# A change to a kernel

A Trainium2 kernel in Tile. Each change is traced through the code before it is run; then its result is given, and at the end why.

## The inputs

From the reference program:

~~~python
kernel_name = 'mk_vit_tower_d2_tok_img256_9cb0e7'
~~~

The reference program's inputs, by name, type and shape:

~~~text
x: float32 [4, 3, 224, 224]
L0_tok_ln1_g: float32 [192]
L0_tok_ln1_b: float32 [192]
L0_tok_W1: float32 [192, 256]
L0_tok_b1: float32 [256]
L0_tok_ln2_g: float32 [256]
L0_tok_ln2_b: float32 [256]
L0_tok_Wp1: float32 [256, 256]
L0_tok_bp1: float32 [256]
L0_tok_lnp_g: float32 [256]
L0_tok_lnp_b: float32 [256]
L0_tok_Wp2: float32 [256, 256]
L0_tok_bp2: float32 [256]
L0_attn_gamma: float32 [256]
L0_attn_beta: float32 [256]
L0_attn_Wq: float32 [256, 256]
L0_attn_Wk: float32 [256, 256]
L0_attn_Wv: float32 [256, 256]
L0_attn_Wg: float32 [256, 256]
L0_attn_bg: float32 [256]
L0_attn_Wo: float32 [256, 256]
L0_attn_bo: float32 [256]
L0_ffn_router_w1: float32 [256, 128]
L0_ffn_router_b1: float32 [128]
L0_ffn_router_w2: float32 [128, 6]
L0_ffn_router_b2: float32 [6]
L0_ffn_expert_w1: float32 [6, 256, 256]
L0_ffn_expert_b1: float32 [6, 256]
L0_ffn_expert_w2: float32 [6, 256, 256]
L0_ffn_expert_b2: float32 [6, 256]
L0_ffn_expert_w3: float32 [6, 256, 256]
L0_ffn_expert_b3: float32 [6, 256]
L1_attn_W_qkv: float32 [256, 768]
L1_attn_b_qkv: float32 [768]
L1_attn_W_out: float32 [256, 256]
L1_attn_b_out: float32 [256]
L1_ffn_sW1: float32 [256, 256]
L1_ffn_sb1: float32 [256]
L1_ffn_sW2: float32 [256, 128]
L1_ffn_sb2: float32 [128]
L1_ffn_sW3: float32 [128, 256]
L1_ffn_sb3: float32 [256]
L1_ffn_eW1: float32 [4, 256, 128]
L1_ffn_eb1: float32 [4, 128]
L1_ffn_eW2: float32 [4, 128, 64]
L1_ffn_eb2: float32 [4, 64]
L1_ffn_eW3: float32 [4, 64, 256]
L1_ffn_eb3: float32 [4, 256]
L1_ffn_gW: float32 [256, 4]
L1_ffn_gb: float32 [4]
~~~

## The kernel

This version passes the check below. Parts that the changes do not touch are left out, as marked.

~~~python
import math
from contextlib import ExitStack
import concourse.bass as bass
import concourse.tile as tile
from concourse import mybir
from concourse.masks import make_identity
from concourse._compat import with_exitstack
F32 = mybir.dt.float32
I32 = mybir.dt.int32
AF = mybir.ActivationFunctionType
ALU = mybir.AluOpType
AX = mybir.AxisListType
P = 128
TT = 128
NI = 4
TPI = 6
HP = 28
SEQ = HP * HP
LEFT = SEQ - TPI * TT
NT = NI * TPI + 1
LT = NT - 1
QP = NI * HP
TOK = NI * SEQ
# ... lines 24 to 29 left out
GT = 4
# ... lines 31 to 33 left out
HALF = SEQ // 2
# ... lines 35 to 41 left out
NEARLY = -(-(2 * 2 * TPI * TT - E0 * (BLK - 1)) // BLK)
# ... lines 43 to 50 left out
def tile_vit_tower(ctx: ExitStack, tc: tile.TileContext, a: dict, out: bass.AP):
    nc = tc.nc
    const = ctx.enter_context(tc.tile_pool(name="const", bufs=1))
    res = ctx.enter_context(tc.tile_pool(name="res", bufs=1))
    small = ctx.enter_context(tc.tile_pool(name="small", bufs=3))
# ... lines 56 to 58 left out
    psum_s = ctx.enter_context(tc.tile_pool(name="psum_s", bufs=1, space=bass.MemoryType.PSUM))
# ... lines 60 to 68 left out
    def bias_relu(dst, src, bias):
        turn[0] += 1
        if turn[0] % 3:
            nc.scalar.activation(dst, src, AF.Relu, bias=bias)
        else:
            nc.vector.tensor_scalar(dst, src, bias, 0.0, ALU.add, ALU.max)
# ... lines 75 to 78 left out
    zero = const.tile([P, 1], F32, tag="zero", name="zero")
    nc.vector.memset(zero, 0.0)
    ones = const.tile([P, 1], F32, tag="ones", name="ones")
    nc.vector.memset(ones, 1.0)
# ... lines 83 to 94 left out
    before = const.tile([TT, TT], F32, tag="before", name="before")
# ... lines 96 to 99 left out
    live = const.tile([P, 1], F32, tag="live", name="live")
    nc.gpsimd.memset(live, 0.0)
    ofimage = const.tile([P, NI], F32, tag="ofimage", name="ofimage")
    nc.gpsimd.memset(ofimage, 0.0)
    for b in range(NI):
# ... lines 105 to 108 left out
    def want(key, src, n, width=P):
        rows[key] = sum(k for _, k, _ in plan)
# ... lines 111 to 122 left out
    nrows = sum(k for _, k, _ in plan)
# ... lines 124 to 171 left out
    for b in range(NI):
# ... lines 173 to 197 left out
    def ln_stats(src, n, twice=False):
        st = small.tile([TT, GT, 6], F32, tag="st", name="st")
        mv = small.tile([TT, GT, 2], F32, tag="mv", name="mv")
# ... lines 201 to 203 left out
        r = small.tile([TT, GT], F32, tag="rstd", name="rstd")
        nc.scalar.activation(r[:, :n], mv[:, :n, 1], AF.Sqrt, bias=eps[:TT])
        nc.vector.reciprocal(r[:, :n], r[:, :n])
        if twice:
            v2 = small.tile([TT, GT], F32, tag="v2", name="v2")
            nc.vector.tensor_tensor(v2[:, :n], r[:, :n], r[:, :n], ALU.mult)
            nc.vector.tensor_tensor(v2[:, :n], v2[:, :n], mv[:, :n, 1], ALU.mult)
            nc.scalar.activation(v2[:, :n], v2[:, :n], AF.Sqrt, bias=eps[:TT])
# ... lines 212 to 238 left out
    def mm_rows(tiles, xT, w, name, chunks=2):
        pm = ps_tile(name)[:TT].rearrange("p (t d) -> p t d", t=2)
        for i, t in enumerate(tiles):
# ... lines 242 to 248 left out
    def halves(tiles):
        return [tiles[i : i + 2] for i in range(0, len(tiles), 2)]
# ... lines 251 to 256 left out
    def left(x):
        return x.rearrange("p (b n) -> p b n", b=NI)[:, :, TPI * TT :]
    def left_of(x):
        return x.rearrange("p (b n) -> p b n", b=NI)[:, :, :LEFT]
# ... lines 261 to 263 left out
    pL = tokp.tile([P, 2, NI, SEG], F32, tag="pL", name="pL")
# ... lines 265 to 358 left out
    def patch_stds(k):
# ... lines 360 to 368 left out
        nc.scalar.activation(
# ... lines 370 to 372 left out
            v, AF.Sqrt, bias=eps[:QP], scale=1.0 / PD,
# ... lines 374 to 444 left out
    def pixels(c, t):
        if t == LT:
            return pL[:, c].rearrange("p b n -> p (b n)")
        n0 = t // TPI * SEQ + t % TPI * TT
        return pTf[:, c, n0 : n0 + TT]
    def first_rows(g):
        for _ in first_steps(g):
            pass
    def first_steps(g):
        tiles = turns[g]
        n = len(tiles)
        y = tokp.tile([TT, GT, D], F32, tag="y", name="y", bufs=2)
        st = small.tile([TT, GT, 6], F32, tag="st", name="st")
        mv = small.tile([TT, GT, 2], F32, tag="mv", name="mv")
# ... lines 459 to 467 left out
        r = small.tile([TT, GT], F32, tag="rstd", name="rstd")[:, :n]
        nc.vector.tensor_tensor(r, mv[:, :n, 0], mv[:, :n, 0], ALU.mult)
        nc.vector.tensor_tensor(r, r, mv[:, :n, 1], ALU.add)
        nc.scalar.activation(r, r, AF.Sqrt, bias=zero[:TT])
        nc.vector.reciprocal(r, r)
        yield
        st = small.tile([TT, GT, 6], F32, tag="st", name="st")
        mv = small.tile([TT, GT, 2], F32, tag="mv", name="mv")
# ... lines 476 to 481 left out
        yield
        r = small.tile([TT, GT], F32, tag="rstd", name="rstd")[:, :n]
        nc.scalar.activation(r, mv[:, :n, 1], AF.Sqrt, bias=eps[:TT])
# ... lines 485 to 492 left out
    def turned_rows(g):
# ... lines 494 to 496 left out
        def put(c, pt):
            nc.scalar.activation(
                xT[:, c, : n * TT], pt, AF.Silu, scale=col("lnp_g", c), bias=col("lnp_b", c)
# ... lines 500 to 510 left out
    def last_rows(g):
        sT = third.pop(g)
        tiles = turns[g]
        for two in halves(range(len(tiles))):
            nc.vector.tensor_tensor(
                some(h, [tiles[j] for j in two]),
                mm_rows(two, lambda c, j: sT[:, c, cut(j, 1)], Wp2, "pwp2"),
                over(bp2, len(two)), ALU.add,
# ... lines 519 to 521 left out
        tiles = groups[g]
        return ln_stats(lambda j: h[:, tiles[j], :], len(tiles), twice=True)
    def second_rows(g, stats):
        mv, r = stats
        xn = xns[g] = tokw.tile([TT, GT, D], F32, tag="xn", name="xn", bufs=3)
        for j, t in enumerate(groups[g]):
# ... lines 528 to 538 left out
    with tc.manual_schedule(engines=by_hand):
        steps = first_steps(n - 1)
        next(steps)
        third[n - 2] = turned_rows(n - 2)
        next(steps)
        last_rows(n - 3)
        for _ in steps:
            pass
# ... lines 547 to 552 left out
    def top2(lg, n, E, w):
        def b(x):
            return x.unsqueeze(2).to_broadcast([TT, n, E])
        def t3(tag, e=E):
            return small.tile([TT, GT, e], F32, tag=f"{tag}{E}", name=tag)[:, :n, :]
        def t2(tag):
            return small.tile([TT, GT], F32, tag=tag, name=tag)[:, :n]
# ... lines 560 to 606 left out
    def layer1_weights():
# ... lines 608 to 612 left out
                    pt[:, k, c * P : (c + 1) * P],
                    Wqkv[:, c, 2 * D + k * P : 2 * D + (k + 1) * P], ident,
                )
        bvs = w1p.tile([P, 2, P], F32, tag="bvs", name="bvs")
        for k in range(2):
            nc.vector.tensor_copy(bvs[:, k, :], col("bv", k).to_broadcast([P, P]))
        nc.vector.tensor_copy(WvT, pt)
        yield
        Wvo = w1p.tile([P, 2, D], F32, tag="Wvo", name="Wvo")
        for c in range(2):
            pw = ps_tile("pwvo")[:, :D]
            for k in range(2):
                nc.tensor.matmul(
                    pw, WvT[:, k, c * P : (c + 1) * P], Wout[:, k, :],
                    start=(k == 0), stop=(k == 1),
                )
            nc.scalar.copy(Wvo[:, c, :], pw)
        yield
        bvo = w1p.tile([P, D], F32, tag="bvo", name="bvo")
        pw = ps_tile("pbvo")[:, :D]
        for k in range(2):
            nc.tensor.matmul(pw, bvs[:, k, :], Wout[:, k, :], start=(k == 0), stop=(k == 1))
        nc.vector.tensor_copy(bvo, pw)
        bres = bout
        nc.vector.tensor_tensor(bres, bout, bvo[:TT], ALU.add)
        lw.extend((Wvo, bvo, bres))
        yield
    scale = REP / math.sqrt(CHEAD) / math.sqrt(REP * SEQ)
    keys = layer0.enter_context(tc.tile_pool(name="keys", bufs=1, reuse_waits="tile"))
    kq = keys.tile([P, 2 * TOK + 4 * SEQ], F32, tag="kq", name="kq")
    kT = kq[:, : 2 * TOK].rearrange("p (c n) -> p c n", c=2)
    qT2 = kq[:, 2 * TOK :].rearrange("p (s c n) -> p s c n", s=2, c=2)
    att = ctx.enter_context(ExitStack())
# ... lines 646 to 651 stand in the diff
    scatters = []
    def q_mm(s, o):
        if s >= NI:
            return
        pqs[s, o] = [
            mm_t(
                HALF, Wq, slice(o * P, (o + 1) * P),
                lambda c: mT[:, c, s * SEQ + i * HALF :][:, :HALF], "pq",
            )
            for i in range(2)
        ]
    def q_copy(s, o):
        if s >= NI:
            return
        if o == 0:
            qTs[s] = qT2[:, s % 2]
        for i, pq in enumerate(pqs.pop((s, o))):
            nc.scalar.copy(qTs[s][:, o, i * HALF : (i + 1) * HALF], pq)
    def gate_mm(s, o):
        pgs[s, o] = [
            mm_t(
                HALF, Wg, slice(o * P, (o + 1) * P),
                lambda c: mT[:, c, s * SEQ + i * HALF :][:, :HALF], "pg",
            )
            for i in range(2)
        ]
    def gate_act(s, o):
        gate = gates[s, o] = attr.tile([P, SEQ], F32, tag="gate", name="gate")
        for i, pg in enumerate(pgs.pop((s, o))):
            nc.scalar.activation(
                gate[:, i * HALF : (i + 1) * HALF], pg, AF.Tanh, bias=bgh[:, o : o + 1], scale=0.5
            )
    def products(s, o, ts=range(NI)):
        if s >= NI:
            return
        if s not in atts:
            atts[s] = small.tile([P, 2, NI], F32, tag="part", name="part")
        for t in ts:
            prod = attm.tile([P, SEQ], F32, tag="prod", name="prod")
            nc.vector.scalar_tensor_tensor(
# ... lines 692 to 698 stand in the diff
            start=True, stop=True,
        )
        plv = pl[:, : 2 * NI].rearrange("p (o t) -> p o t", t=NI)
        w = atts[s] = small.tile([P, 2, NI], F32, tag="att", name="att")
        mx = small.tile([P, 2], F32, tag="mx0", name="mx0")
# ... lines 704 to 714 stand in the diff
        acc, v, w = oTs[s][:, o, n0 : n0 + n], vT[:, o, n0 : n0 + n], atts[s][:, o, 0:1]
        if eng is nc.scalar:
            nc.scalar.activation(acc, v, AF.Copy, scale=w)
        else:
            nc.vector.tensor_scalar(acc, v, w, None, ALU.mult)
    def values(s, o, n0, n, ts=range(1, NI)):
        acc = oTs[s][:, o, n0 : n0 + n]
        for t in ts:
            nc.vector.scalar_tensor_tensor(
                acc, vT[:, o, t * SEQ + n0 : t * SEQ + n0 + n], atts[s][:, o, t : t + 1], acc,
                ALU.mult, ALU.add,
            )
        if NI - 1 in ts:
            nc.vector.scalar_tensor_tensor(
                acc, gates[s, o][:, n0 : n0 + n], 1.0, acc, ALU.add, ALU.mult
            )
    oL = attr.tile([P, 2, NI, SEG], F32, tag="oL", name="oL", bufs=1)
    nc.gpsimd.memset(oL, 0.0)
    def keep_left(s):
        nc.vector.tensor_copy(oL[:, :, s, :LEFT], oTs[s][:, :, TPI * TT :])
    def attended(s, two):
        if s not in sums:
            sums[s] = [
                small.tile([TT, TPI + 1], F32, tag=tag, name=tag) for tag in ("nm7", "ss7", "r7")
            ]
        nm, ss, r = sums[s]
        pm = mm_rows(
            two, lambda c, j: (
                oL[:, c].rearrange("p b n -> p (b n)") if j == TPI else oTs[s][:, c, cut(j, 1)]
            ), Wo, "pwo"
        )
        for i, j in enumerate(two):
            ht = h[:, s * TPI + j, :]
            nc.vector.scalar_tensor_tensor(
                ht, pm[:, i, :], 1.0, ht, ALU.mult, ALU.add, accum_out=nm[:, j : j + 1]
            )
        part = nm[:, two[0] : two[-1] + 1]
        nc.vector.tensor_scalar(part, part, -1.0 / D, None, ALU.mult)
        for j in two:
            nc.scalar.activation(
                junk, h[:, s * TPI + j, :], AF.Square, bias=nm[:, j : j + 1],
                accum_out=ss[:, j : j + 1],
            )
    def scales_of(u):
        b, j0, n = u
        nm, ss, r = (x[:, j0 : j0 + n] for x in sums[b])
        nc.scalar.activation(r, ss, AF.Sqrt, scale=1.0 / D, bias=eps[:TT])
    def shifts_of(u):
        b, j0, n = u
# ... lines 764 to 772 stand in the diff
            dst, src = rows0[b][:, j, :], h[:, b * TPI + j, :]
            m, v = nm[:, j : j + 1], r[:, j : j + 1]
            if both and j % 2:
                nc.vector.tensor_scalar(dst, src, v, m, ALU.mult, ALU.add)
            else:
                nc.scalar.activation(dst, src, AF.Identity, scale=v, bias=m)
    def pieces(u):
        b, j0, n = u
        return [(k, min(GT, n - k)) for k in range(0, n, GT)]
    def turn_part(u, both=False):
        b, j0, n = u
        def put(c, pt):
            dst = xT[:, c, cut(k, m)]
            if both and c:
                nc.vector.tensor_copy(dst, pt)
            else:
                nc.scalar.copy(dst, pt)
        xT = turned0[u] = route.tile([P, 2, SEQ], F32, tag="xT0", name="xT0")
        for k, m in pieces(u):
            transposed(rows0[b][:, j0 + k : j0 + k + m], m, put)
    def router(u):
        xT = turned0[u]
        rT = turned0[u] = route.tile([P, SEQ], F32, tag="rT0", name="rT0")
        for k, m in pieces(u):
            nc.scalar.activation(
                rT[:, cut(k, m)],
                mm_t(m * TT, rw1, slice(0, P), lambda c: xT[:, c, cut(k, m)], "pr"),
                AF.Relu, bias=col("router_b1"),
            )
    def router_logits(u):
        b, j0, n = u
        rT = turned0.pop(u)
        pr = psum_s.tile([P, 512], F32, tag="pss", name="plg")
        for j in range(n):
            nc.tensor.matmul(
                pr[:TT, j * E0 : (j + 1) * E0], rT[:, cut(j, 1)], rw2, start=True, stop=True
            )
        logits0[u] = pr[:TT, : n * E0].rearrange("p (j e) -> p j e", e=E0)
    running = [None]
    def choose(u):
        b, j0, n = u
        def t7(tag, *shape):
            return small.tile([TT, *shape], F32, tag=tag, name=tag)
        def wide(x):
            return x.unsqueeze(2).to_broadcast([TT, n, E0])
        rk = rank[E0][:TT].unsqueeze(1).to_broadcast([TT, n, E0])
        lg = t7("lg7", n, E0)
        nc.vector.tensor_tensor(lg, logits0.pop(u), over(rb2, n), ALU.add)
        m = t7("m7", n)
        nc.vector.tensor_reduce(m, lg, AX.X, ALU.max)
        nc.vector.tensor_tensor(lg, lg, wide(m), ALU.subtract)
        sel = t7("sel7", 2, n, E0)
        nc.vector.scalar_tensor_tensor(sel[:, 0], lg, 0.0, rk, ALU.is_equal, ALU.mult)
        nc.vector.tensor_reduce(m, sel[:, 0], AX.X, ALU.max)
        nc.vector.tensor_tensor(sel[:, 0], sel[:, 0], wide(m), ALU.is_equal)
        left = t7("left7", n, E0)
        nc.vector.scalar_tensor_tensor(left, sel[:, 0], -1e30, lg, ALU.mult, ALU.add)
        second = t7("second7", n)
        nc.vector.tensor_reduce(second, left, AX.X, ALU.max)
        nc.vector.tensor_tensor(sel[:, 1], left, wide(second), ALU.is_equal)
        nc.vector.tensor_tensor(sel[:, 1], sel[:, 1], rk, ALU.mult)
        nc.vector.tensor_reduce(m, sel[:, 1], AX.X, ALU.max)
        nc.vector.tensor_tensor(sel[:, 1], sel[:, 1], wide(m), ALU.is_equal)
        if b * TPI + j0 + n == NT:
            nc.vector.tensor_scalar(sel[:, :, n - 1], sel[:, :, n - 1], live, None, ALU.mult)
        tiles = t7("tiles7", n + 1, E0)
        if running[0] is None:
            nc.vector.memset(tiles[:, 0, :], 0.0)
        else:
            nc.vector.tensor_copy(tiles[:, 0, :], running[0])
        nc.vector.tensor_tensor(tiles[:, 1:, :], sel[:, 0], sel[:, 1], ALU.add)
        if n == 6:
            odd = tiles[:, :6].rearrange("p (k i) e -> p k i e", i=2)
            nc.vector.tensor_tensor(odd[:, :, 1], odd[:, :, 1], odd[:, :, 0], ALU.add)
            nc.vector.tensor_tensor(
                tiles[:, 2:4], tiles[:, 2:4], over(tiles[:, 1], 2), ALU.add
            )
            nc.vector.tensor_tensor(tiles[:, 6], tiles[:, 6], tiles[:, 5], ALU.add)
            nc.vector.tensor_tensor(tiles[:, 4:], tiles[:, 4:], over(tiles[:, 3], 3), ALU.add)
        else:
            for j in range(n):
                nc.vector.tensor_tensor(tiles[:, j + 1], tiles[:, j + 1], tiles[:, j], ALU.add)
        running[0] = tiles[:, n, :]
        picked[u] = sel, tiles
        mixed[u] = lg, second
    def count(u):
        b, j0, n = u
        sel, tiles = picked[u]
        pc = psum_s.tile([P, 512], F32, tag="pss", name="pcount")
        out_ = pc[:TT, : n * E0]
        for k in range(2):
            nc.tensor.matmul(
                out_, before, sel[:, k].rearrange("p j e -> p (j e)"), start=(k == 0), stop=False
            )
        nc.tensor.matmul(
            out_, allones[:TT, :TT], tiles[:, :n, :].rearrange("p j e -> p (j e)"), start=False, stop=True
        )
        picked[u] = sel, out_.rearrange("p (j e) -> p j e", e=E0)
    def send(u):
        b, j0, n = u
        t0 = b * TPI + j0
        sel, before_ = picked.pop(u)
        at = small.tile([TT, n, E0], F32, tag="at7", name="at7")
        nc.vector.tensor_tensor(at, before_, over(base0, n), ALU.add)
        nc.vector.tensor_tensor(
            sel, sel, at.unsqueeze(1).to_broadcast([TT, 2, n, E0]), ALU.mult
        )
        place = small.tile([TT, 2, n], F32, tag="place7", name="place7")
        nc.vector.tensor_reduce(place, sel, AX.X, ALU.add)
        if t0 + n == NT:
            nc.vector.tensor_tensor(place[:, :, n - 1], place[:, :, n - 1], spare, ALU.add)
        nc.vector.tensor_copy(pos[:, :, t0 : t0 + n], place)
        for j in range(n):
            for k in range(2):
                put = nc.gpsimd.indirect_dma_start(
                    out=xrows[:, :],
                    out_offset=bass.IndirectOffsetOnAxis(
                        ap=pos[:, k, t0 + j : t0 + j + 1], axis=0
                    ),
                    in_=rows0[b][:, j0 + j, :], in_offset=None,
                )
                tc.declare_no_dep(put.ins, group="scatter", reason="distinct rows")
                tc.add_to_no_dep_group("scatter", put.ins)
                if b >= 2:
                    tc.declare_no_dep(put.ins, group="early block", reason="distinct rows")
                    tc.add_to_no_dep_group("late scatter", put.ins)
                scatters.append(put.ins.name)
    def rows_in_all():
        often = small.tile([TT, QMAX, E0], F32, tag="often", name="often", bufs=1)
        nc.vector.tensor_copy(often, running[0].unsqueeze(1).to_broadcast([TT, QMAX, E0]))
        pn = psum_s.tile([P, 512], F32, tag="pss", name="ptotal")[:NQ, :1]
        nc.tensor.matmul(
            pn, often.rearrange("p q e -> p (q e)"), ones[:TT], start=True, stop=True
        )
        return pn
    def numbered(these):
        pp = psum_s.tile([P, 512], F32, tag="pss", name="pplace")[:NQ, :1]
        nc.tensor.matmul(pp, before[:NQ, :NQ], these, start=True, stop=True)
        place = small.tile([NQ, 1], F32, tag="place", name="place", bufs=1)
        nc.vector.tensor_copy(place, pp)
        return place
    def meta_of(these, place, n):
        here = small.tile([NQ, NBLK], F32, tag="here", name="here", bufs=1)[:, :n]
        nc.vector.tensor_scalar(here, blk[:, :n], place, these, ALU.is_equal, ALU.mult)
        pm = psum_s.tile([P, 512], F32, tag="pss", name="pmeta")
        for k in range(3):
            nc.tensor.matmul(
                pm[:1, k * n : (k + 1) * n], tcol[:, k + 1 : k + 2], here, start=True, stop=True
            )
        meta = small.tile([1, 3, n], I32, tag=f"meta{n}", name="meta", bufs=1)
        nc.vector.tensor_tensor(
            meta, pm[:1, : 3 * n].rearrange("r (k i) -> r k i", k=3), shift[:, :, :n], ALU.add
        )
        return meta
    metas = {}
# ... lines 928 to 940 stand in the diff
        pn = rows_in_all()
        yield
        some_, used = flag("some"), flag("used")
        nc.vector.tensor_tensor(some_, pn, tcol[:, 0:1], ALU.is_gt)
        nc.vector.scalar_tensor_tensor(
            used, pn, -float(SMALL), tcol[:, 0:1], ALU.add, ALU.is_gt
        )
        nc.vector.tensor_tensor(some_, some_, used, ALU.subtract)
        nc.vector.tensor_tensor(used, used, taken, ALU.subtract)
        place = numbered(used)
        yield
        metas[1] = meta_of(used, place, NFULL - NEARLY)
        over_ = flag("over")
        nc.vector.tensor_scalar(
            over_, place, float(NFULL - NEARLY), used, ALU.is_ge, ALU.mult
        )
        nc.vector.tensor_tensor(some_, some_, over_, ALU.add)
        yield
        pp = psum_s.tile([P, 512], F32, tag="pss", name="psmall")[:NQ, :2]
        nc.tensor.matmul(pp[:, 0:1], before[:NQ, :NQ], some_, start=True, stop=True)
        nc.tensor.matmul(pp[:, 1:2], before[:NQ, :NQ], over_, start=True, stop=False)
        nc.tensor.matmul(pp[:, 1:2], allones[:NQ, :NQ], some_, start=False, stop=True)
        place2 = flag("place2", 2)
        nc.vector.tensor_copy(place2, pp)
        heres = flag("heres", 2 * NSMALL).rearrange("r (i n) -> r i n", i=2)
        for i, these in enumerate((some_, over_)):
            nc.vector.tensor_scalar(
                heres[:, i], blk[:, :NSMALL], place2[:, i : i + 1], these,
                ALU.is_equal, ALU.mult,
            )
        yield
        pm = psum_s.tile([P, 512], F32, tag="pss", name="pmetas")
# ... lines 973 to 979 left out
        meta = small.tile([1, 3, NSMALL], I32, tag="metas", name="meta", bufs=1)
# ... lines 981 to 985 left out
        yield
    def mix1(u):
        lg, second = mixed[u]
        nc.scalar.activation(lg, lg, AF.Exp)
        nc.scalar.activation(second, second, AF.Exp)
    def mix2(u):
        b, j0, n = u
        lg, second = mixed[u]
        z = small.tile([TT, n], F32, tag="z7", name="z7")
        nc.vector.tensor_reduce(z, lg, AX.X, ALU.add)
        nc.vector.reciprocal(z, z)
        nc.vector.scalar_tensor_tensor(second, second, 1.0, z, ALU.subtract, ALU.mult)
        nc.scalar.activation(second, second, AF.Exp)
    def mix3(u):
        b, j0, n = u
        t0 = b * TPI + j0
        lg, second = mixed.pop(u)
        first = wk[:, 0, t0 : t0 + n]
        z = small.tile([TT, n], F32, tag="z7", name="z7")
        nc.vector.tensor_scalar(z, second, 1.0, None, ALU.add)
        nc.vector.reciprocal(first, z)
        nc.vector.tensor_tensor(wk[:, 1, t0 : t0 + n], second, first, ALU.mult)
    def turn_second(g):
# ... lines 1009 to 1012 left out
        at = slice(t0 // TPI * SEQ + t0 % TPI * TT, t0 // TPI * SEQ + (t0 % TPI + 3) * TT)
        def put(c, pt):
            def to(dst, src):
                nc.scalar.activation(
                    dst, src, AF.Identity, scale=col("gamma", c), bias=col("beta", c)
# ... lines 1018 to 1027 left out
    def projected(g, w, dst):
        n = len(groups[g])
        t0 = groups[g][0]
        at = slice(t0 // TPI * SEQ + t0 % TPI * TT, t0 // TPI * SEQ + (t0 % TPI + 3) * TT)
# ... lines 1032 to 1037 left out
            if n > 3:
                nc.scalar.copy(left(dst[:, o, :]), left_of(pm[:, 3 * TT :]))
    def keys_values(g):
        projected(g, Wk, kT)
        if g + 2 < len(groups):
            stats = second_norm(g + 2)
        if g == 0:
            third[n - 1] = turned_rows(n - 1)
        turn_second(g + 1)
        projected(g, Wv, vT)
        if g == 0:
            last_rows(n - 1)
        if g + 2 < len(groups):
            second_rows(g + 2, stats)
        t0 = groups[g][0]
        for ht, k in ((h[:, t0 : t0 + 3, :], 3), (h[:, LT:, :], 1))[: len(groups[g]) - 2]:
            nc.vector.tensor_tensor(ht, ht, over(bo, k), ALU.add)
    with tc.manual_schedule(engines=by_hand):
        turn_second(0)
        last_rows(n - 2)
        second_rows(1, second_norm(1))
        keys_values(0)
        for g in range(1, len(groups)):
            keys_values(g)
            if g == 1:
                for o in range(2):
                    q_mm(0, o)
                    q_copy(0, o)
            if g % 2 and g + 1 < len(groups):
                for o in range(2):
                    products(0, o, [g // 2])
    front.close()
    route = attention.enter_context(
# ... lines 1071 to 1131 stand in the diff
    order = [(0, i) for i in range(NEARLY)] + [(1, i) for i in range(FIRST)]
    order += [(2, i) for i in range(NSMALL)]
    order += [(1, i) for i in range(FIRST, NFULL - NEARLY)]
    def meta(k, i):
        which, j = order[i]
        return metas[which][0:1, k, j : j + 1]
    def pieces_of(i):
        return 1 if order[i][0] == 2 else 2
    def load(i):
        if i >= NBLK:
            return
        row = rowof[i] = nc.sync.value_load(meta(0, i), min_val=0, max_val=DUMMY)
        n = pieces_of(i)
        x = inT[i] = work[0].tile([P, 2, D], F32, tag="xb", name="xb", bufs=4)[:, :n]
        get = nc.sync.dma_start(
            out=x, in_=xrows[bass.ds(row, n * P), :].rearrange("(t p) d -> p t d", p=P)
        )
        if i < NEARLY:
            tc.declare_no_dep(get.ins, group="late scatter", reason="distinct rows")
            tc.add_to_no_dep_group("early block", get.ins)
        for name in scatters[: scattered if i < NEARLY else None]:
            tc.add_manual_dep(
                get.ins, name,
                mybir.DependencyInfo(
                    mybir.DependencyClass.Sync, mybir.DependencyReason.DATA
                ),
                reason="rows scattered",
            )
    def own_weights(i):
        if i >= NBLK:
            return
        off = nc.vector.value_load(meta(1, i), min_val=0, max_val=(E0 - 1) * EW)
        w = own[i] = work[0].tile([P, EW], F32, tag="own", name="own", bufs=3)
# ... lines 1165 to 1177 left out
    def hidden(i, k):
# ... lines 1179 to 1183 left out
        for o in range(2):
            pm = ps_tile("pb")[:, :n]
            for c in range(2):
                nc.tensor.matmul(
                    pm, wm[:, c, o * P : (o + 1) * P], src[:, c, :],
                    start=(c == 0), stop=(c == 1),
                )
            b = w[:, 6 * D + 2 * k + o : 6 * D + 2 * k + o + 1]
            if o == 0 or i < NEARLY:
                nc.scalar.activation(dst[:, o, :], pm, AF.Relu, bias=b)
            else:
                nc.vector.tensor_scalar(dst[:, o, :], pm, b, 0.0, ALU.add, ALU.max)
        (hid2 if k else h1s)[i] = dst
    def rows_back(i):
        src, w = hid2.pop(i), own.pop(i)
        wm = w[:, 4 * D : 6 * D].rearrange("p (c n) -> p c n", c=2)
        n = pieces_of(i)
        pm = ps_tile("pyb").rearrange("p (t d) -> p t d", t=2)[:, :n]
        for t in range(n):
            for c in range(2):
                nc.tensor.matmul(
                    pm[:, t, :], src[:, c, t * P : (t + 1) * P], wm[:, c, :],
                    start=(c == 0), stop=(c == 1),
                )
        off = nc.vector.value_load(meta(2, i), min_val=0, max_val=(E0 - 1) * D)
        y = work[0].tile([P, 2, D], F32, tag="yb", name="yb")[:, :n]
        nc.vector.tensor_tensor(
            y, pm, eb3[:, bass.ds(off, D)].unsqueeze(1).to_broadcast([P, n, D]), ALU.add
        )
        put = nc.sync.dma_start(
            out=yrows[bass.ds(rowof.pop(i), n * P), :].rearrange("(t p) d -> p t d", p=P), in_=y
        )
        tc.declare_no_dep(put.ins, group="fetched", reason="other rows")
    s = NI - 1
# ... lines 1218 to 1232 stand in the diff
    ewf[0] = ew.rearrange("p e n -> p (e n)")
    eb3 = work[0].tile([P, E0 * D], F32, tag="eb3", name="eb3", bufs=1)
    nc.gpsimd.dma_start(
        out=eb3, in_=a["L0_ffn_expert_b3"].rearrange("e n -> (e n)").partition_broadcast(P)
    )
    with tc.manual_schedule(engines=by_hand | {ENG.SP}):
        for i, name in enumerate(("expert_w1", "expert_w2", "expert_w3")):
            for c in range(2):
                nc.sync.dma_start(
                    out=ew[:, :, (2 * i + c) * D : (2 * i + c + 1) * D],
                    in_=a[f"L0_ffn_{name}"].rearrange("e (c p) n -> c p e n", p=P)[c],
                )
        for i in range(4):
            load(i)
        first_value(s, 0, 0, GN, nc.vector)
        first_value(s, 1, 0, GN, nc.scalar)
        rows_of_part(u)
        mix1(past)
        values(s, 0, 0, GN)
        values(s, 1, 0, GN)
        turn_part(u)
        mix2(past)
        for o in range(2):
            first_value(s, o, *rest, nc.scalar)
        values(s, 0, *rest, range(1, 3))
        attended(s, [0, 1])
        values(s, 0, *rest, range(3, NI))
        attended(s, [2, 3])
        mix3(past)
        values(s, 1, *rest)
        keep_left(s)
        router(u)
        scales_of(ua)
        router_logits(u)
        attended(s, [4, 5])
        shifts_of(ua)
        rows_of_part(ua)
        attended(s, [6])
# ... lines 1271 to 1273 left out
        choose(u)
        turned(0)
        turn_part(ua)
        own_weights(0)
        scales_of(ub)
        count(u)
        hidden(0, 0)
        shifts_of(ub)
        rows_of_part(ub, both=True)
        own_weights(1)
        turned(1)
        router(ua)
        send(u)
        hidden(0, 1)
        turn_part(ub, both=True)
        router_logits(ua)
# ... lines 1290 to 1293 left out
        choose(ua)
        router(ub)
        turned(2)
        hidden(1, 1)
        count(ua)
        hidden(2, 0)
        send(ua)
        rows_back(1)
        load(5)
        router_logits(ub)
# ... lines 1304 to 1306 left out
        choose(ub)
# ... lines 1308 to 1311 left out
        count(ub)
        turned(4)
        hidden(3, 1)
        send(ub)
# ... lines 1316 to 1319 left out
        steps = later_blocks()
        hidden(4, 1)
        next(steps)
        hidden(5, 0)
        next(steps)
        rows_back(4)
        next(steps)
# ... lines 1327 to 1331 left out
        next(steps)
        hidden(6, 0)
        next(steps)
        rows_back(5)
        load(9)
        for v in (u, ua, ub):
            mix1(v)
        hidden(6, 1)
        for v in (u, ua, ub):
            mix2(v)
        for v in (u, ua, ub):
            mix3(v)
# ... lines 1344 to 1350 left out
    units = [(b, j0, 3) for b in range(NI) for j0 in (0, 3)]
    LU = len(units)
    units.append((NI - 1, TPI, 1))
    XW = D + 8
    linear = ctx.enter_context(ExitStack())
    lina = linear.enter_context(
        tc.tile_pool(name="lina", bufs=2, side="right", reuse_waits="tile")
# ... lines 1358 to 1367 left out
    xaM = lina.tile([TT, NI, D + 2], F32, tag="xaM", name="xaM", bufs=1)
    for xa in (*xas, xaL):
        nc.gpsimd.memset(xa[:, :, D : D + 2], 1.0)
    xTs, qTs, uks, qks, sums, gs, kvos, stats, ys = ({} for _ in range(9))
    def fetch(u):
        if u >= len(units):
            return
        b, j0, n = units[u]
        y = ys[u] = own_of(lina, u, [TT, UT, 2, D], "ys", 3)
        for j in range(n):
            for k in range(2):
                t = b * TPI + j0 + j
# ... lines 1380 to 1385 left out
    def stats_one(u, j):
        if u >= len(units) or j >= units[u][2]:
            return
        b, j0, n = units[u]
        t = b * TPI + j0 + j
# ... lines 1391 to 1403 left out
        if j == 0:
            st = small.tile([TT, GT, 6], F32, tag="st", name="st")
            mv = small.tile([TT, GT, 2], F32, tag="mv", name="mv")
            stats[u] = st, mv
        st, mv = stats[u]
        nc.vector.bn_stats(st[:, j, :], h[:, b * TPI + j0 + j, :])
# ... lines 1410 to 1413 left out
    def norm_root(u):
        if u >= len(units):
            return
        b, j0, n = units[u]
        st, mv = stats.pop(u)
        r = small.tile([TT, GT], F32, tag="rstd", name="rstd")
        nc.scalar.activation(r[:, :n], mv[:, :n, 1], AF.Sqrt, bias=eps[:TT])
        stats[u] = mv, r
    def norm_rows(u):
        if u >= len(units):
            return
        b, j0, n = units[u]
        t0 = b * TPI + j0
# ... lines 1427 to 1439 left out
    def residual(u):
        b, j0, n = units[u]
        ht = h[:, b * TPI + j0 :][:, :n]
# ... lines 1443 to 1453 left out
    after = {}
    for u, (b, j0, n) in enumerate(units[:2]):
        last = (b * TPI + j0 + n) * TT
        most = {2: 8, 3: 13}[-(-last // BLK)]
        after[u] = order.index((1, most - 1))
    after[LU] = after[2] = NBLK - 1
    assert after[0] < after[1] < NBLK - 1
    with tc.manual_schedule(engines={ENG.DVE, ENG.SP, ENG.Pool}):
        own_weights(NEARLY)
        turned(NEARLY)
        for i in range(NEARLY, NBLK + 1):
# ... lines 1465 to 1477 left out
            for u, wait, two in ((0, 2, 1), (1, 2, 2)):
                j = (i - 1 - after[u] - wait) * two
                for k in range(j, j + two):
                    if 0 <= k < units[u][2]:
                        stats_one(u, k)
                    elif k == units[u][2]:
# ... lines 1484 to 1524 left out
    def gate(g):
# ... lines 1526 to 1528 left out
        pg = psum_s.tile([P, 512], F32, tag="pss", name="pgate")[:, :TT]
# ... lines 1530 to 1537 left out
        pt = psum_s.tile([P, 512], F32, tag="pss", name="pgT1")[:TT, : 32 * n]
        nc.tensor.transpose(pt, gT[: 32 * n], ident[: 32 * n, : 32 * n])
        lg = small.tile([TT, GT, E1], F32, tag="lg1", name="lg1")[:, :n]
# ... lines 1541 to 1548 left out
        pt = psum_s.tile([P, 512], F32, tag="pss", name="pws")[: 32 * n, :TT]
# ... lines 1550 to 1574 left out
    def qk_mm(u, j):
        if u not in qks:
            qks[u] = own_of(lin, u, [TT, UT, 2 * D], "qk", 2)
            sumsof[u] = (
                small.tile([TT, GT, 2], F32, tag="ss", name="ss"),
                small.tile([TT, GT], F32, tag="s4", name="s4"),
# ... lines 1581 to 1597 left out
    def q_k(u, j0, j1):
        n = units[u][2]
        for j in range(j0, min(j1, n)):
# ... lines 1601 to 1607 left out
    def root(u):
        n = units[u][2]
        s4 = sumsof[u][1]
        nc.scalar.activation(s4[:, :n], s4[:, :n], AF.Sqrt, bias=zero[:TT])
# ... lines 1612 to 1642 left out
    def fold(u, sq):
        b, j0, n = units[u]
        if j0 == 0:
# ... lines 1646 to 1662 left out
    def k_x_tiles(b):
        for c in range(2):
            pg = pgxs[b, c] = ps_tile("pukx")[:, : D + 2]
            for j in range(TPI):
# ... lines 1667 to 1677 left out
    def k_norm(b):
        acc = sums.pop(b)
        pn = psum_s.tile([P, 512], F32, tag="pss", name="pn")
        for c in range(2):
            of_c = slice(c * P, (c + 1) * P)
            nc.tensor.matmul(pn[:, c : c + 1], acc[:, of_c], ones[:TT], start=True, stop=False)
# ... lines 1684 to 1687 left out
        kn = small.tile([P, 2], F32, tag="kn", name="kn")
        nc.scalar.activation(kn, pn[:, :2], AF.Sqrt, scale=float(REP), bias=zero)
# ... lines 1690 to 1692 left out
    def k_x_out(b, kn):
        g = gs[b] = lin.tile([P, 2, D + 2], F32, tag="g", name="g")
        for c in range(2):
            nc.vector.tensor_scalar(
                g[:, c, :], pgxs.pop((b, c)), kn[:, c : c + 1], REP / math.sqrt(REP * SEQ),
# ... lines 1698 to 1714 left out
    def kv_out(b, gT):
        g = gs.pop(b)
        kvo = kvos[b] = lin.tile([P, 2, D], F32, tag="kvo", name="kvo", bufs=NI)
# ... lines 1718 to 1727 left out
    def rows_out(u):
        b, j0, n = units[u]
        xT, qT, kvo = xTs.pop(u), qTs.pop(u), kvos[b]
        for two in halves(range(n)):
            pm = ps_tile("pout")[:TT].rearrange("p (t d) -> p t d", t=2)
            for i, j in enumerate(two):
# ... lines 1734 to 1743 left out
            t = b * TPI + j0 + two[0]
            ht = h[:, t : t + len(two), :]
            done = nc.vector.tensor_tensor(ht, pm[:, : len(two), :], ht, ALU.add)
        return done
    def rows_left():
# ... lines 1749 to 1752 left out
        for c in range(2):
            for b in range(NI):
# ... lines 1755 to 1760 left out
    steps = layer1_weights()
    with tc.manual_schedule(engines=by_hand | {ENG.Pool}):
# ... lines 1763 to 1778 left out
        for b in range(NI):
# ... lines 1780 to 1788 left out
        next(steps)
# ... lines 1790 to 1792 left out
        next(steps)
# ... lines 1794 to 1798 left out
        next(steps)
# ... lines 1800 to 1879 left out
    with tc.tile_pool(name="ffn1", bufs=2) as work:
# ... lines 1881 to 1883 left out
        for g, tiles in enumerate(parts):
# ... lines 1885 to 1895 left out
            def second(e1, r):
# ... lines 1897 to 1903 left out
                nc.scalar.activation(e2, p2[:, :m], AF.Relu, bias=col("eb2_1", r))
# ... lines 1905 to 1914 left out
            pms = [ps_tile("ps3")[:TT, :D] for _ in range(n)]
# ... lines 1916 to 1921 left out
            steps = [(r, j) for r in range(E1 // 2) for j in range(n)]
            if g == len(parts) - 1:
                steps.sort(key=lambda x: x[1])
            for r, j in steps:
# ... lines 1926 to 1929 left out
            for j, t in enumerate(tiles):
                nc.vector.tensor_tensor(h[:, t, :], pms[j], h[:, t, :], ALU.add)
                b, i = divmod(t, TPI)
                eng = nc.scalar if g == len(parts) - 1 and j % 2 else nc.sync
                cuts = [(b, i * TT, 0, TT)]
                if t == LT:
                    cuts = [(k, TPI * TT, k * SEG, LEFT) for k in range(NI)]
# ... lines 1937 to 1952 left out
def kernel(**inputs):
# ... lines 1954 to 1964 left out
    out = nc.dram_tensor("out_0_dram", (NI, REP * SEQ, D), F32, kind="ExternalOutput").ap()
# ... lines 1966 to 1969 left out
~~~

## The check

Each version is built for the chip and then run in the instruction-level simulator with its race detector on. The run must end, and the outputs must be finite and agree with the reference within bounds. A version can fail by a data race, a semaphore race, a deadlock, NaN or inf, wrong values, a read of memory that it has not written, or a refusal by the build. The simulator fills memory that was never written with NaN and refuses most reads of bytes that still belong to an earlier tile. Tile gives a tile its slot at its first write; tiles of one tag take their slots in the order in which the code first writes them, while other ready work may be reordered; a deadlock over slots is found when the kernel is built. The race detector takes semaphore waits and drains, with what follows from them, as order. Queue order serves between TensorE's matmuls and transposes, except in the row-tile case below; on another engine it does not order a compute instruction's write after an earlier compute instruction's read, whatever the distance. It also counts as data races, when nothing orders them, two engines on one PSUM bank and 32-partition quadrant, reads included; two matmuls from different row tiles of one tiling mode into one bank and quadrant; and two Pool instructions in which different Q7 cores both read or both write the same 16 partitions, the cores being counted from each operand's start partition. A wait on an engine's compute instruction covers its earlier compute instructions. Most reads of SBUF or PSUM bytes last written under another tensor's name are refused, padding included.

## Change 1, to the kernel above

~~~diff
--- before.py
+++ after.py
@@ -646,6 +646,7 @@
     attm = att.enter_context(tc.tile_pool(name="attm", bufs=2, reuse_waits="tile"))
     mT = attm.tile([P, 2, TOK], F32, tag="mT", name="mT", bufs=1)
     bgh = small.tile([P, 2], F32, tag="bgh", name="bgh", bufs=1)
+    spot = small.tile([1, 1], F32, tag="spot", name="spot", bufs=1)
     nc.vector.tensor_scalar(bgh, col2("bg"), 0.5, None, ALU.mult)
     qTs, gates, atts, oTs, sums, rows0, turned0, logits0, picked, mixed = ({} for _ in range(10))
     pqs, pgs = {}, {}
@@ -692,7 +693,7 @@
                 prod, qTs[s][:, o, :], 1.0, kT[:, o, t * SEQ : (t + 1) * SEQ],
                 ALU.mult, ALU.mult, accum_out=atts[s][:, o, t : t + 1],
             )
-    def weights_of_images(s):
+    def shares_before(s):
         pl = psum_s.tile([P, 512], F32, tag="pss", name="pl")
         nc.tensor.matmul(
             pl[:, : 2 * NI], headmask, atts[s].rearrange("p o t -> p (o t)"),
@@ -704,11 +705,18 @@
         nc.vector.tensor_reduce(mx, plv, AX.X, ALU.max)
         nc.vector.tensor_tensor(w, plv, mx.unsqueeze(2).to_broadcast([P, 2, NI]), ALU.subtract)
         nc.scalar.activation(w, w, AF.Exp, scale=scale)
+        return mx
+    def shares_after(s, mx):
+        w = atts[s]
         nc.vector.tensor_reduce(mx, w, AX.X, ALU.add)
         nc.vector.reciprocal(mx, mx)
         nc.vector.scalar_tensor_tensor(
             w, w, 0.5, mx.unsqueeze(2).to_broadcast([P, 2, NI]), ALU.mult, ALU.mult
         )
+    def weights_of_images(s):
+        shares_after(s, shares_before(s))
+    def roots_next():
+        nc.scalar.activation(spot, ones[:1], AF.Sqrt, bias=zero[:1])
     def first_value(s, o, n0, n, eng):
         if s not in oTs:
             oTs[s] = attr.tile([P, 2, SEQ], F32, tag="oT", name="oT")
@@ -764,9 +772,11 @@
         nm, ss, r = (x[:, j0 : j0 + n] for x in sums[b])
         nc.vector.reciprocal(r, r)
         nc.vector.tensor_tensor(nm, nm, r, ALU.mult)
-    def rows_of_part(u, both=False):
+    def rows_of_part(u, both=False, part=None):
         b, j0, n = u
         nm, ss, r = sums[b]
+        if part:
+            j0, n = part[0], part[1] - part[0]
         if j0 == 0:
             rows0[b] = route.tile([TT, TPI + 1, D], F32, tag="xn0", name="xn0", bufs=2)
         for j in range(j0, j0 + n):
@@ -928,13 +938,16 @@
     taken = small.tile([NQ, 1], F32, tag="taken", name="taken", bufs=1)
     def early_blocks():
         pn = rows_in_all()
+        yield
         full = small.tile([NQ, 1], F32, tag="full", name="full", bufs=1)
         nc.vector.scalar_tensor_tensor(
             full, pn, -float(BLK), tcol[:, 0:1], ALU.add, ALU.is_ge
         )
         place = numbered(full)
+        yield
         nc.vector.tensor_scalar(taken, place, float(NEARLY), full, ALU.is_lt, ALU.mult)
         metas[0] = meta_of(full, place, NEARLY)
+        yield
     def flag(name, n=1):
         return small.tile([NQ, n], F32, tag=name, name=name, bufs=1)
     def later_blocks():
@@ -1071,61 +1084,76 @@
         tc.tile_pool(name="route", bufs=1, side="right", reuse_waits="tile")
     )
     junk = route.tile([TT, D], F32, tag="junk", name="junk")
+    def added_rows(s):
+        roots_next()
+        past = (s - 2, 0, TPI)
+        if s > 1:
+            products(s, 0, [NI - 1])
+            choose(past)
+        for k, two in enumerate(halves(range(TPI))):
+            if s == 1:
+                products(s, 0, (range(2), [2], [3])[k])
+            elif k == 2:
+                products(s, 1, [0])
+            attended(s - 1, two)
+        if s > 1:
+            count(past)
+    def weighed(s):
+        u, past = (s - 1, 0, TPI), (s - 2, 0, TPI)
+        gate_mm(s, 0)
+        products(s, 1, range(2) if s == 1 else [1])
+        scales_of(u)
+        if s > 1:
+            send(past)
+        shifts_of(u)
+        products(s, 1, range(2, NI))
+        gate_act(s, 0)
+        q_mm(s + 1, 0)
+        q_copy(s + 1, 0)
+        rows_of_part(u, part=(0, 3))
+        mx = shares_before(s)
+        products(s + 1, 0, range(2))
+        shares_after(s, mx)
+        products(s + 1, 0, [2])
+        rows_of_part(u, part=(3, 5))
+        gate_mm(s, 1)
+        for o in range(2):
+            first_value(s, o, 0, SEQ, nc.scalar)
+        rows_of_part(u, part=(5, TPI))
+        gate_act(s, 1)
+        q_mm(s + 1, 1)
+        q_copy(s + 1, 1)
+        values(s, 0, 0, SEQ)
+        if s > 1:
+            mix1(past)
+            mix2(past)
+        turn_part(u)
+        router(u)
+        router_logits(u)
+        values(s, 1, 0, SEQ)
+        keep_left(s)
+        if s > 1:
+            mix3(past)
     with tc.manual_schedule(engines=by_hand):
-        for s in range(NI - 1):
-            u = (s - 1, 0, TPI) if s else None
-            past = (s - 2, 0, TPI) if s >= 2 else None
-            if u:
-                scales_of(u)
-            if s == 0:
-                for o in range(2):
-                    products(0, o, [NI - 1])
-                weights_of_images(0)
-            gate_mm(s, 0)
-            gate_mm(s, 1)
-            gate_act(s, 0)
-            if s:
-                products(s, 1, range(2))
-            if u:
-                shifts_of(u)
-                rows_of_part(u)
-                products(s, 1, range(2, NI))
-            if s:
-                weights_of_images(s)
-            if u:
-                turn_part(u)
-            first_value(s, 0, 0, SEQ, nc.vector)
-            first_value(s, 1, 0, SEQ, nc.scalar)
-            gate_act(s, 1)
-            if past:
-                mix1(past)
-            if u:
-                router(u)
-                router_logits(u)
-            values(s, 0, 0, SEQ)
-            q_mm(s + 1, 0)
-            q_copy(s + 1, 0)
-            if past:
-                mix2(past)
-            if u:
-                choose(u)
-                count(u)
-            q_mm(s + 1, 1)
-            q_copy(s + 1, 1)
-            values(s, 1, 0, SEQ, range(1, 3))
-            if u:
-                send(u)
-            if past:
-                mix3(past)
-            values(s, 1, 0, SEQ, range(3, NI))
-            keep_left(s)
-            products(s + 1, 0, range(2))
-            for k, two in enumerate(halves(range(TPI))):
-                attended(s, two)
-                if k < 2:
-                    products(s + 1, 0, [2 + k])
-            if s == 2:
-                early_blocks()
+        for o in range(2):
+            products(0, o, [NI - 1])
+        weights_of_images(0)
+        gate_mm(0, 0)
+        gate_mm(0, 1)
+        gate_act(0, 0)
+        first_value(0, 0, 0, SEQ, nc.vector)
+        first_value(0, 1, 0, SEQ, nc.scalar)
+        gate_act(0, 1)
+        values(0, 0, 0, SEQ)
+        for o in range(2):
+            q_mm(1, o)
+            q_copy(1, o)
+        values(0, 1, 0, SEQ)
+        keep_left(0)
+        for s in range(1, NI - 1):
+            added_rows(s)
+            weighed(s)
+        added_rows(NI - 1)
     ewf, work, scattered = [None], [None], len(scatters)
     own, rowof, inT, hid2, h1s = ({} for _ in range(5))
     FIRST = 3
@@ -1218,15 +1246,24 @@
     past, u, ua, ub = (s - 2, 0, TPI), (s - 1, 0, TPI), (s, 0, GT), (s, GT, TPI + 1 - GT)
     rest = (GN, SEQ - GN)
     with tc.manual_schedule(engines=by_hand):
+        steps = early_blocks()
+        next(steps)
+        gate_mm(s, 0)
+        products(s, 1, [1])
         scales_of(u)
-        gate_mm(s, 0)
+        next(steps)
+        products(s, 1, [2])
+        shifts_of(u)
+        send(past)
+        next(steps)
+        products(s, 1, [3])
+        gate_act(s, 0)
+        mx = shares_before(s)
         gate_mm(s, 1)
-        gate_act(s, 0)
-        products(s, 1, range(2))
-        shifts_of(u)
+        for _ in steps:
+            pass
         gate_act(s, 1)
-        products(s, 1, range(2, NI))
-        weights_of_images(s)
+        shares_after(s, mx)
     att.close()
     work[0] = layer0.enter_context(tc.tile_pool(name="blocks", bufs=2, reuse_waits="tile"))
     ew = keys.tile([P, E0, EW], F32, tag="kq", name="ew")
~~~

### Trace

1. Hunks in order.
- Hunk 1: new `spot`, small pool, [1,1], bufs=1.
- Hunks 2 and 3: `weights_of_images` is split into `shares_before` (one `pss` tile, `att`, `mx0`) and `shares_after`; new `roots_next` on ScalarE.
- Hunk 4: `rows_of_part` gains `part`.
- Hunk 5: `early_blocks` becomes a generator with three yields; `pss` tiles `ptotal`, `pplace`, `pmeta`.
- Hunk 6: the loop over s becomes `added_rows` and `weighed`; `choose`, `count`, `send` of a part move one image later.
- Hunk 7: the tail drives `early_blocks` in steps and calls `send(past)`; `scales_of`, `shifts_of`, `gate_act` and the shares are reordered.

2. Hunk 1 and `roots_next`: `nc.scalar.activation(spot, ones[:1], AF.Sqrt, bias=zero[:1])`. `ones` and `zero` are [P,1], written by VectorE memsets near the top; output, input and bias are all one partition by one element in SBUF. `spot` is written several times and read by none of the printed lines, so no unwritten byte is consumed. It costs 32 bytes per partition. Legal and closed.

3. Shares split: does `mx` survive until `shares_after`? The tag `mx0` has the pool's three slots, and each s makes one `mx0`. In `weighed(1)` only `products(2, 0, ...)` and `rows_of_part` stand between the halves. Those products make a `part` tile, not an `mx0`. `atts[s]` was set to the `att` tile in `shares_before(s)`, and `shares_after(s, mx)` reads the same entry; `products(s + 1, 0, ...)` writes `atts[s + 1]`. Closed.

4. `rows_of_part(u, part=...)`: the first call is `(0, 3)`, so j0=0, n=3 and `rows0[b]` is allocated. Next `(3, 5)` gives j=3,4 and `(5, TPI)` gives j=5. All six rows are written before `turn_part(u)`, which transposes `rows0[b][:, 0:4]` and `[:, 4:6]`. Later calls without `part` keep their old ranges. Closed by `for j in range(j0, j0 + n)`.

5. Products coverage. For s=1: `added_rows(1)` calls `products(1, 0, ...)` with 0,1, then 2, then 3; `weighed(1)` does column 1 with 0,1 and 2,3. For s=2: `weighed(1)` makes column 0 with 0,1 and 2; `added_rows(2)` adds `[3]` and `products(2, 1, [0])`; `weighed(2)` adds `[1]` and `range(2, NI)`. For s=3: `weighed(2)` makes column 0 with 0..2; `added_rows(3)` adds column 0, image 3, and column 1, image 0; the tail adds 1, 2, 3. Every column is written before `shares_before`. The queries also exist: `q_mm(s + 1, 0)` and its copy precede column 0, and the o=1 pair precedes column 1. Closed.

6. Parts and mixes. `weighed(1)` ends u=(0,0,6) with `router_logits`. `added_rows(2)` does `choose` and `count` for (0,0,6); `weighed(2)` sends it and runs its three mixes. `weighed(2)` also routes (1,0,6); `added_rows(3)` does `choose` and `count` for (1,0,6). The tail has `send(past)` with past=(1,0,6). Its mixes remain in the next block. Each dictionary key is made before it is popped. The running count seen by `early_blocks` covers images 0 and 1, as `NEARLY` assumes. Closed for values.

7. The `pss` tag. The pool is `psum_s = ... tile_pool(name="psum_s", bufs=1, ...)`, and every printed `pss` call passes no `bufs`, so there is one slot. Who holds it, in code order?
- `weighed(1)`: `pl` is read to the end by the subtract in `shares_before`, then `plg` of part 0 is written.
- `added_rows(2)`: `choose` reads `plg` with `nc.vector.tensor_tensor(lg, logits0.pop(u), ...)`; then `count` writes `pcount`.
- `weighed(2)`: `send(past)` reads `pcount` before `shares_before(2)` writes `pl`. Good. Then `plg` of part 1.
- `added_rows(3)`: `choose` reads `plg`; `count((1,0,6))` writes `pcount`.
- Tail: the first `pss` first write is not preceded by `send(past)`.

8. The tail in detail. `steps = early_blocks()` followed by `next(steps)` runs `pn = rows_in_all()`. That takes `psum_s.tile([P, 512], F32, tag="pss", name="ptotal")` and writes it by `nc.tensor.matmul(pn, often..., ones[:TT], ...)`. The only slot belongs to `pcount` of (1,0,6). `picked[u] = sel, out_...` kept a view of that tile, and its reader is `nc.vector.tensor_tensor(at, before_, over(base0, n), ALU.add)` inside `send(past)`. The tile's release depends on all its accessors, that read included.

9. Does the read come later than something that needs `ptotal`? The tail's VectorE order is: `often` copy, `products(3, 1, [1])`, then at the second `next(steps)` the instruction `nc.vector.scalar_tensor_tensor(full, pn, ...)`, the matmul for `pplace` in `numbered(full)`, and `nc.vector.tensor_copy(place, pp)`. Then come `products(3, 1, [2])`, `shifts_of(u)`, and only then `send(past)` with the `at` instruction. So VectorE must finish `full`, which reads `ptotal`, before reaching `at`, which frees `pcount`.

10. The cycle written out: `ptotal` matmul waits for the slot; the slot waits for `at`; `at` stands behind `full` on VectorE; `full` waits for the `ptotal` matmul. A second loop goes through `pplace`, also a `pss` tile demanded before `at`.

11. Could reordering break the cycle? `at` itself needs only `pcount` and `base0`, so a free VectorE could take it early. The block is under `with tc.manual_schedule(engines=by_hand)`. The definition of `by_hand` is left out. Other blocks write `by_hand | {ENG.SP}` and `by_hand | {ENG.Pool}`, which adds SP and Pool to a set that plausibly holds the compute engines; the VectorE interleaving here is written by hand, which suggests that VectorE is in the set. With VectorE kept in code order the cycle cannot be cut.

12. Could `pcount` and `ptotal` share the bank without a wait? Both are [P, 512] fp32, 2 KiB, one whole PSUM bank by the Trainium skill's PSUM page, so one slot holds one of them. Closed: no second slot exists in the printed text.

13. Scatter waits, briefly. `scattered = len(scatters)` is evaluated before the tail's `send(past)`, so it is now 1 part × 6 × 2 = 12, where formerly two parts gave 24. Early loads add manual waits on `scatters[:scattered]`, so image 1's twelve scatters lose their explicit waits. With b=1 they are not in the `late scatter` group, so ordinary tracking on `xrows` may still order them; how it treats several writers declared independent is not printed. This is a possible data race, met only after the kernel builds.

14. Generator count: three `next(steps)` stop at the three yields, and `for _ in steps: pass` exhausts the rest, which is empty. `metas[0]` is set in the third step, before `load(0)`. `shares_before(s)` in the tail follows `pmeta`'s reader in `meta_of`, so that later `pss` turn is sound.

15. Weighing: the slot cycle at the first `next(steps)` of the tail rests on printed lines, `bufs=1` and the place of `send(past)`, and is met while the kernel is built. The shortened scatter list is only possible and would show later. The forecast is a deadlock over the `pss` slot; the remaining doubt is the membership of VectorE in `by_hand`.

Verdict before the run: it deadlocks (chance of passing: 4 in 100).

### Result

The version deadlocked.

~~~text
DeadlockException: Deadlock detected!
Tile ew_2338 (needed by I-2343, InstDMACopy from kernel.py::1278) is waiting for a slot of tag 'kq' of pool 'keys' (bufs=1); all of that tag's slots are held by kq_1254.
Tile ptotal_2237 (needed by I-2238, InstMatmult from kernel.py::914) is waiting for a slot of tag 'pss' of pool 'psum_s' (bufs=1); all of that tag's slots are held by pcount_2228.
If the tiles on a line above must be live at the same time, raise bufs= for their tag or give some of them another tag.
  line 2003, in kernel: with tile.TileContext(nc) as tc:
~~~

## Trying a fix

Step 10's loop is the message's second line: ptotal_2237, needed by I-2238, waits for pcount_2228. The kq line likely follows, with the last products stuck. Sending image 1 straight after `added_rows(NI - 1)` also precedes `len(scatters)`, restoring step 13's 24 waits.

~~~diff
--- before.py
+++ after.py
@@ -1155,4 +1155,5 @@
             weighed(s)
         added_rows(NI - 1)
+        send((NI - 3, 0, TPI))
     ewf, work, scattered = [None], [None], len(scatters)
     own, rowof, inT, hid2, h1s = ({} for _ in range(5))
@@ -1255,5 +1256,4 @@
         products(s, 1, [2])
         shifts_of(u)
-        send(past)
         next(steps)
         products(s, 1, [3])
~~~

The read of `pcount` now precedes `ptotal` on VectorE, so each `pss` tile is read out before the next is written. `kq` then gets its last products and frees its slot for `ew`. Counting 24 scatters covers both images for the early loads. No tile is added and `xn0` still holds two images. A fault in the reordered blocks hidden by the deadlock remains the main risk. Chance of passing: 83 in 100.

The patched version passed the check.

The run confirms that reading `pcount` out before `ptotal` removes the deadlock, and that nothing else stops the patched version, which was not run on a chip. It cures the slot cycle: `send` of image 1 no longer stands among the tail's steps, and the rest of the change stays. Placing `send(past)` directly before `steps = early_blocks()` would also break the cycle. The need for 24 waits was not tested alone.

## Why change 1 failed

The deciding rule is Tile's slot rule: with one slot, a tile's last read has to be able to run before the next tile of the tag is written. The cycle comes from `bufs=1` on `psum_s` and from the hand-kept order. Before the change, `send(u)` at s = 2 stood ahead of `early_blocks()`, so `pcount` had been read out before the totals asked for the slot.

On a chip. The build stops while the instructions are being ordered, so no program exists and nothing reaches a chip.

The trace in hindsight. The forecast was right. Steps 8 to 10 decided it.

Step 3 is false in "only `products(2, 0, ...)` and `rows_of_part` stand between the halves": between `shares_before` and `shares_after` stands only `products(s + 1, 0, range(2))`. The `rows_of_part` call for (0, 3) comes before the first and the one for (3, 5) after the second. Its conclusion on `mx0` holds.

Step 9 lists the matmul for `pplace` within VectorE's order. That matmul is `nc.tensor.matmul` and runs on TensorE; VectorE meets it through the copy that reads `pp`. The order of `full`, that copy and `at` on VectorE is as the step says.

Step 11 guessed that VectorE is in `by_hand`, whose definition is left out; the deadlock agrees with the guess.

Step 13's doubt does not arise in the patched version: `send((NI - 3, 0, TPI))` runs before `len(scatters)` is taken, so the count is 24 again. Whether a count of 12 would have raced is not shown by these runs.

To carry over. When a change moves calls across each other in a hand-ordered block, list the tiles of each tag in order of first write, and check that the last use of each can run before the tile that takes over its slot is written: nothing that the kept order puts ahead of that use may depend on the later tile, directly or through other engines. With `bufs=1` the later tile is the next one of the tag. Check as well any count, such as `len(scatters)`, that is taken between the old place of a call and its new one.
